# A change to a kernel

A Trainium2 kernel in Tile. Each change is traced through the code before it is run; then its result is given, and at the end why.

## The reference

~~~python
import numpy as np
import jax
import jax.numpy as jnp
def _softmax(x, axis=-1):
    return jax.nn.softmax(x, axis=axis)
def _gelu(x):
    return jax.nn.gelu(x, approximate=True)
def _silu(x):
    return jax.nn.silu(x)
def _sigmoid(x):
    return jax.nn.sigmoid(x)
def _layernorm(x, axis=-1, eps=1e-05):
    m = jnp.mean(x, axis=axis, keepdims=True)
    v = jnp.var(x, axis=axis, keepdims=True)
    return (x - m) / jnp.sqrt(v + eps)
def _scatter_add(tgt, idx, src, axis=0):
    return tgt.at[idx].add(src)
def _segment_sum(src, seg, n):
    return jax.ops.segment_sum(src, seg, n)
kernel_name = 'mk_flamingo_gated_d1_seqx_r4_b667d5'
def setup_inputs(seed: int=0):
    np.random.seed(seed)
    _w = jnp.asarray
    def _rec_inputs():
        import jax
        import jax.numpy as jnp
        _rk = jax.random.key(seed)
        x = -0.0003929 + 0.9999 * jax.random.normal(jax.random.fold_in(_rk, 1), (4, 512, 256), jnp.float32)
        _lenS = 512 - jax.random.randint(jax.random.fold_in(_rk, 7), (4,), 0, max(1, 512 // 4) + 1, jnp.int32)
        _lenS2 = 1601 - jax.random.randint(jax.random.fold_in(_rk, 8), (4,), 0, max(1, 1601 // 4) + 1, jnp.int32)
        _ctx_1024P = jax.random.normal(jax.random.fold_in(_rk, 11), (4, 16, 256), jnp.float32)
        _ctx_1024c = jax.random.dirichlet(jax.random.fold_in(_rk, 511), 0.3 * jnp.ones((16,), jnp.float32), (4, 1601))
        _ctx_1024t = jnp.einsum('bsk,bkd->bsd', _ctx_1024c, _ctx_1024P)
        _ctx_1024t = _ctx_1024t * jax.lax.rsqrt(jnp.mean(jnp.square(_ctx_1024t)) + 1e-12) * 0.953939
        ctx_1024 = -0.000514642 + 1.00011 * (_ctx_1024t + 0.3 * jax.random.normal(jax.random.fold_in(_rk, 611), (4, 1601, 256), jnp.float32))
        itok_BxS_0_511 = jax.random.randint(jax.random.fold_in(_rk, 12), (4, 512), 0, 128, jnp.int32)
        _g = jax.random.normal(jax.random.fold_in(_rk, 9001), (2, 1), jnp.float32)
        _g = jnp.sign(_g) * jnp.maximum(jnp.abs(_g), 1.0) + (_g == 0) * 1.0
        g_xattn = _g[0]
        g_ffn = _g[1]
        return (x, ctx_1024, itok_BxS_0_511, g_xattn, g_ffn)
    x, ctx_1024, itok_BxS_0_511, g_xattn, g_ffn = _rec_inputs()
    def _L0_xattn_setup():
        import jax, jax.numpy as jnp
        import numpy as np
        Q_DIM = 256
        KV_DIM = 256
        D_ATTN = 256
        N_HEADS = 16
        HDIM = D_ATTN // N_HEADS
        LOOKBACK = 3
        KW = LOOKBACK + 1
        SCALE = HDIM ** (-0.5)
        B, LQ, LKV = (4, 1024, 128)
        def _split_heads(x):
            b, l, _ = x.shape
            return x.reshape(b, l, N_HEADS, HDIM).transpose(0, 2, 1, 3)
        key = jax.random.key(seed)
        ks = jax.random.split(key, 6)
        q = jax.random.normal(ks[0], (B, LQ, Q_DIM), dtype=jnp.float32)
        kv_src = jax.random.normal(ks[1], (B, LKV, KV_DIM), dtype=jnp.float32)
        seg_id = jnp.sort(jax.random.randint(ks[2], (B, LQ), 0, LKV), axis=-1)
        Wq = jax.random.normal(ks[3], (D_ATTN, Q_DIM), dtype=jnp.float32) * Q_DIM ** (-0.5)
        Wkv = jax.random.normal(ks[4], (2 * D_ATTN, KV_DIM), dtype=jnp.float32) * KV_DIM ** (-0.5)
        Wo = jax.random.normal(ks[5], (Q_DIM, D_ATTN), dtype=jnp.float32) * D_ATTN ** (-0.5)
        return {'q': q, 'kv_src': kv_src, 'seg_id': seg_id, 'Wq': Wq, 'Wkv': Wkv, 'Wo': Wo}
    _L0_xattn_all = _L0_xattn_setup()
    _L0_xattn_in = {k: v for k, v in _L0_xattn_all.items() if k in ('Wq', 'Wkv', 'Wo')}
    del _L0_xattn_all
    def _L0_ffn_setup():
        import jax, jax.numpy as jnp
        import numpy as np
        TOP_K = 2
        key = jax.random.key(seed)
        ks = jax.random.split(key, 6)
        B, S, H, F, E = (4, 512, 256, 1024, 8)
        scale = 0.02
        x = jax.random.normal(ks[0], (B, S, H), dtype=jnp.float32)
        gate_w = jax.random.normal(ks[1], (E, H), dtype=jnp.float32) * scale
        w1 = jax.random.normal(ks[2], (E, H, F), dtype=jnp.float32) * scale
        b1 = jnp.zeros((E, F), dtype=jnp.float32)
        w2 = jax.random.normal(ks[3], (E, F, H), dtype=jnp.float32) * scale
        b2 = jnp.zeros((E, H), dtype=jnp.float32)
        return {'x': x, 'gate_w': gate_w, 'w1': w1, 'b1': b1, 'w2': w2, 'b2': b2}
    _L0_ffn_all = _L0_ffn_setup()
    _L0_ffn_in = {k: v for k, v in _L0_ffn_all.items() if k in ('gate_w', 'w1', 'b1', 'w2', 'b2')}
    del _L0_ffn_all
    return {'x': x, 'ctx_1024': ctx_1024, 'itok_BxS_0_511': itok_BxS_0_511, 'g_xattn': g_xattn, 'g_ffn': g_ffn, 'L0_xattn_Wq': _L0_xattn_in['Wq'], 'L0_xattn_Wkv': _L0_xattn_in['Wkv'], 'L0_xattn_Wo': _L0_xattn_in['Wo'], 'L0_ffn_gate_w': _L0_ffn_in['gate_w'], 'L0_ffn_w1': _L0_ffn_in['w1'], 'L0_ffn_b1': _L0_ffn_in['b1'], 'L0_ffn_w2': _L0_ffn_in['w2'], 'L0_ffn_b2': _L0_ffn_in['b2']}
def reference(x, ctx_1024, itok_BxS_0_511, g_xattn, g_ffn, L0_xattn_Wq, L0_xattn_Wkv, L0_xattn_Wo, L0_ffn_gate_w, L0_ffn_w1, L0_ffn_b1, L0_ffn_w2, L0_ffn_b2):
    import jax
    import jax.numpy as jnp
    def _L0_xattn_ref(q, kv_src, seg_id, Wq, Wkv, Wo):
        import jax, jax.numpy as jnp
        import numpy as np
        Q_DIM = 256
        KV_DIM = 256
        D_ATTN = 256
        N_HEADS = 16
        HDIM = D_ATTN // N_HEADS
        LOOKBACK = 3
        KW = LOOKBACK + 1
        SCALE = HDIM ** (-0.5)
        B, LQ, LKV = (4, 1024, 128)
        def _split_heads(x):
            b, l, _ = x.shape
            return x.reshape(b, l, N_HEADS, HDIM).transpose(0, 2, 1, 3)
        b, lq, _ = q.shape
        lkv = kv_src.shape[1]
        qh = _split_heads(q @ Wq.T)
        kv = kv_src @ Wkv.T
        k, v = jnp.split(kv, 2, axis=-1)
        kh = _split_heads(k)
        vh = _split_heads(v)
        offsets = jnp.arange(KW)
        gather = seg_id[:, :, None] - offsets
        neg_mask = gather < 0
        gc = jnp.clip(gather, 0, lkv - 1)
        b_idx = jnp.arange(b)[:, None, None]
        k_sel = kh[b_idx, :, gc].transpose(0, 3, 1, 2, 4)
        v_sel = vh[b_idx, :, gc].transpose(0, 3, 1, 2, 4)
        scores = jnp.einsum('bhqd,bhqkd->bhqk', qh, k_sel) * SCALE
        neg_inf = jnp.finfo(scores.dtype).min
        scores = jnp.where(neg_mask[:, None, :, :], neg_inf, scores)
        probs = jax.nn.softmax(scores, axis=-1)
        out = jnp.einsum('bhqk,bhqkd->bhqd', probs, v_sel)
        out = out.transpose(0, 2, 1, 3).reshape(b, lq, D_ATTN)
        return out @ Wo.T
    def _L0_ffn_ref(x, gate_w, w1, b1, w2, b2):
        import jax, jax.numpy as jnp
        import numpy as np
        TOP_K = 2
        E = gate_w.shape[0]
        gate_logits = jnp.einsum('bsh,eh->bse', x, gate_w)
        gate_probs = jax.nn.softmax(gate_logits, axis=-1)
        top_v, top_i = jax.lax.top_k(gate_probs, TOP_K)
        onehot = jax.nn.one_hot(top_i, E, dtype=x.dtype)
        comb_w = jnp.einsum('bsk,bske->bse', top_v, onehot)
        out = jnp.zeros_like(x)
        for e in range(E):
            h = jax.nn.silu(jnp.einsum('bsh,hf->bsf', x, w1[e]) + b1[e])
            y = jnp.einsum('bsf,fh->bsh', h, w2[e]) + b2[e]
            out = out + y * comb_w[..., e:e + 1]
        return out
    x = x + jnp.tanh(g_xattn[0]) * _L0_xattn_ref(_layernorm(x, axis=-1), ctx_1024, itok_BxS_0_511, L0_xattn_Wq, L0_xattn_Wkv, L0_xattn_Wo)
    x = x + jnp.tanh(g_ffn[0]) * _L0_ffn_ref(_layernorm(x, axis=-1), L0_ffn_gate_w, L0_ffn_w1, L0_ffn_b1, L0_ffn_w2, L0_ffn_b2)
    return x
_drawn_inputs = setup_inputs
def setup_inputs(seed=0):
    import zlib
    import numpy as np
    out = dict(_drawn_inputs(seed))
    spreads = {'L0_ffn_b1': (0.0, 0.8), 'L0_ffn_b2': (0.0, 0.381)}
    factors = {}
    for name, (base, spread) in spreads.items():
        noise = np.random.default_rng([zlib.crc32(name.encode()), seed]).standard_normal(out[name].shape)
        drawn = base * np.exp(spread * noise) if base else spread * noise
        out[name] = jnp.asarray(drawn.astype(out[name].dtype))
    for name, factor in factors.items():
        out[name] = (out[name] * factor).astype(out[name].dtype)
    return out
~~~

## The kernel

This version passes the check below.

~~~python
from contextlib import ExitStack
import concourse.bass as bass
import concourse.tile as tile
from concourse import mybir
from concourse.bass import ts
from concourse.masks import make_identity
from concourse._compat import with_exitstack
F32 = mybir.dt.float32
I32 = mybir.dt.int32
U32 = mybir.dt.uint32
AF = mybir.ActivationFunctionType
ALU = mybir.AluOpType
AX = mybir.AxisListType
P = 128
KW = 4
EPS = 1e-5
FMAX = 3.4028234663852886e38
@with_exitstack
def gated_xattn_moe(
    ctx: ExitStack,
    tc: tile.TileContext,
    x: bass.AP,
    kvT: bass.AP,
    seg: bass.AP,
    g_xattn: bass.AP,
    g_ffn: bass.AP,
    wq: bass.AP,
    wkv: bass.AP,
    wo: bass.AP,
    gw: bass.AP,
    w1: bass.AP,
    b1: bass.AP,
    w2: bass.AP,
    b2: bass.AP,
    out: bass.AP,
    B: int,
    LKV: int,
):
    nc = tc.nc
    NTOK, D = x.shape
    E = b2.shape[0]
    F = b1.shape[1] * P
    NT = NTOK // P
    KD = D // P
    NF = F // P
    H, HD = 16, 16
    TPB = NT // B
    GMAX = 2
    sizes = [2, 2, 1, 1, 1, 1] + [2] * ((NT - 8) // 2)
    GROUPS = [(sum(sizes[:i]), n) for i, n in enumerate(sizes)]
    EDGE = KW - 1
    LKW = LKV + 2 * EDGE
    TOPK = 2
    CAP = NTOK + P
    ROW = D + 2 * E
    NS = (NTOK * TOPK + E * (P - 1)) // P
    PE, SP = mybir.EngineType.PE, mybir.EngineType.SP
    SYNC = mybir.DependencyInfo(mybir.DependencyClass.Sync, mybir.DependencyReason.DATA)
    def surely(tiles):
        return max(0, -((E * (P - 1) - TOPK * P * tiles) // P))
    def at_most(tiles):
        return TOPK * tiles
    const = ctx.enter_context(tc.tile_pool(name="const", bufs=1))
    dram = ctx.enter_context(tc.tile_pool(name="dram", bufs=1, space=bass.MemoryType.DRAM))
    near = [dram.tile([P + EDGE, 2 * D], F32, name=f"near{b}") for b in range(B)]
    every = dram.tile([B * LKW, 2 * D], F32, name="every")
    xs = dram.tile([E * CAP + P, ROW], F32, name="xs")
    xv = x.rearrange("(t p) d -> p t d", p=P)
    ov = out[0:NTOK].rearrange("(t p) d -> p t d", p=P)
    seg_i = const.tile([P, NT], I32, name="seg_i")
    nc.sync.dma_start(out=seg_i, in_=seg)
    src0 = const.tile([P, KD, P], F32, name="src0")
    nc.sync.dma_start(out=src0, in_=kvT[:, :, EDGE : EDGE + P])
    wkv_sb = const.tile([P, KD, 2 * D], F32, name="wkv_sb")
    nc.scalar.dma_start(out=wkv_sb, in_=wkv)
    wq_sb = const.tile([P, KD, D], F32, name="wq_sb")
    wo_sb = const.tile([P, KD, D], F32, name="wo_sb")
    gates = const.tile([P, 2], F32, name="gates")
    nc.scalar.dma_start(out=wq_sb, in_=wq)
    nc.scalar.dma_start(out=gates[:, 0:1], in_=g_xattn.partition_broadcast(P))
    nc.scalar.dma_start(out=gates[:, 1:2], in_=g_ffn.partition_broadcast(P))
    x_sb = const.tile([P, NT, D], F32, name="x_sb")
    XC = 4
    for c in range(NT // XC):
        nc.sync.dma_start(out=x_sb[:, ts(c, XC), :], in_=xv[:, ts(c, XC), :])
    gw_sb = const.tile([P, KD, E], F32, name="gw_sb")
    w2_sb = const.tile([P, E * NF, D], F32, name="w2_sb")
    nc.scalar.dma_start(out=wo_sb, in_=wo)
    nc.scalar.dma_start(out=gw_sb, in_=gw)
    ident = const.tile([P, P], F32, name="ident")
    make_identity(nc, ident)
    all_one = const.tile([P, P], F32, name="all_one")
    nc.vector.memset(all_one, 1.0)
    upto = const.tile([P, P], F32, name="upto")
    nc.gpsimd.affine_select(
        out=upto,
        in_=all_one,
        pattern=[[1, P]],
        compare_op=ALU.is_gt,
        fill=0.0,
        base=0,
        channel_multiplier=-1,
    )
    lowere = const.tile([P, E, E], F32, name="lowere")
    nc.gpsimd.memset(lowere, 0.0)
    for e in range(E):
        nc.gpsimd.memset(lowere[:, e, 0 : e + 1], 1.0)
    def iota_f(name, shape, pattern, base=0, cm=0):
        t_i = const.tile(shape, I32, name=name + "_i")
        nc.gpsimd.iota(t_i, pattern=pattern, base=base, channel_multiplier=cm)
        t_f = const.tile(shape, F32, name=name)
        nc.gpsimd.tensor_copy(t_f, t_i)
        return t_f
    NJ = NTOK // P
    eid = iota_f("eid", [P, E], [[1, E]])
    ebase = iota_f("ebase", [P, E], [[CAP, E]])
    pbase = iota_f("pbase", [P, E], [[CAP, E]], cm=1)
    jfull = iota_f("jfull", [P, NJ], [[P, NJ]], base=P)
    sid = iota_f("sid", [P, NS], [[1, NS]])
    srow = iota_f("srow", [P, NS], [[P, NS]])
    tokid = const.tile([P, NT + 1], I32, name="tokid")
    nc.gpsimd.iota(tokid, pattern=[[P, NT + 1]], base=0, channel_multiplier=1)
    padrow = const.tile([P, ROW], F32, name="padrow")
    nc.gpsimd.memset(padrow, 0.0)
    nc.gpsimd.tensor_copy(
        padrow[:, D:ROW].rearrange("p (e c) -> p e c", c=2)[:, :, 1].bitcast(I32),
        tokid[:, NT : NT + 1].to_broadcast([P, E]),
    )
    zero = const.tile([P, E], F32, name="zero")
    nc.gpsimd.memset(zero, 0.0)
    entry = const.tile([P, 2, NS], F32, name="entry")
    nc.gpsimd.memset(entry[:, 0, :], 0.0)
    nc.gpsimd.memset(entry[:, 1, :], float(E * CAP))
    seg_f = const.tile([P, NT], F32, name="seg_f")
    nc.vector.tensor_copy(seg_f, seg_i)
    neg = const.tile([P, NT, KW], F32, name="neg")
    for o in range(KW):
        nc.vector.tensor_scalar(
            neg[:, :, KW - 1 - o], seg_f, float(o), -FMAX, ALU.is_lt, ALU.mult
        )
    win = const.tile([P, NT], F32, name="win")
    nc.vector.tensor_scalar(win, seg_f, 0.0, float(LKV - 1 + EDGE), ALU.max, ALU.min)
    top = const.tile([P, 1], F32, name="top")
    nc.vector.tensor_reduce(top, win, AX.X, ALU.max)
    idx_near = const.tile([P, NT], I32, name="idx_near")
    nc.vector.tensor_scalar(idx_near, win, float(P - 1), None, ALU.min)
    idx_every = const.tile([P, NT], I32, name="idx_every")
    for b in range(B):
        nc.vector.tensor_scalar(
            idx_every[:, ts(b, TPB)], win[:, ts(b, TPB)], float(b * LKW), None, ALU.add
        )
    def project(pool, psum, src, n, table, first, name):
        pkv = psum.tile([P, 2 * D], F32, tag="m", name=f"pkv_{name}")
        for k in range(KD):
            nc.tensor.matmul(
                pkv[0:n], src[:, k, 0:n], wkv_sb[:, k, :], start=(k == 0), stop=(k == KD - 1)
            )
        kv = pool.tile([P, 2 * D], F32, tag="kv", name=f"kv_{name}")
        nc.scalar.copy(kv[0:n], pkv[0:n])
        nc.sync.dma_start(out=table[first : first + n, :], in_=kv[0:n])
        return kv
    def project_near(pool, psum, src, b):
        kv = project(pool, psum, src, P, near[b], EDGE, f"near{b}")
        nc.sync.dma_start(
            out=near[b][0:EDGE, :].unsqueeze(0),
            in_=kv[0:1, :].unsqueeze(1).to_broadcast([1, EDGE, 2 * D]),
        )
    def gather(out, table, rows, idx):
        nc.gpsimd.indirect_dma_start(
            out=out.rearrange("p o d -> p (o d)"),
            out_offset=None,
            in_=bass.AP(
                tensor=table.tensor,
                offset=table.offset,
                ap=[[2 * D, rows], [1, 2 * D]],
            ),
            in_offset=bass.IndirectOffsetOnAxis(ap=idx, axis=0),
        )
    def gather_near(out, t):
        gather(out, near[t // TPB], P + EDGE, idx_near[:, t : t + 1])
    def moments(mv, x, name):
        st = stat.tile([P, 6], F32, tag="st", name=f"st_{name}")
        nc.vector.bn_stats(st, x)
        nc.vector.bn_aggr(mv, st)
    def rsqrt(pool, mv, rs, nm, n, name):
        v = pool.tile([P, n], F32, tag=f"v{n}", name=f"v_{name}")
        t = pool.tile([P, n], F32, tag=f"nt{n}", name=f"nt_{name}")
        g = nc.vector
        g.tensor_scalar(v, mv[:, :, 1], EPS, None, ALU.add)
        g.tensor_scalar(
            rs.bitcast(I32), v.bitcast(I32), -0.5, float(0x5F3759DF), ALU.mult, ALU.add
        )
        for _ in range(3):
            g.scalar_tensor_tensor(t, rs, -0.5, v, ALU.mult, ALU.mult)
            g.tensor_tensor(t, t, rs, ALU.mult)
            g.scalar_tensor_tensor(rs, t, 1.5, rs, ALU.add, ALU.mult)
        g.scalar_tensor_tensor(nm, mv[:, :, 0], -1.0, rs, ALU.mult, ALU.mult)
    mva = const.tile([P, NT, 2], F32, name="mva")
    rsa = const.tile([P, NT], F32, name="rsa")
    nma = const.tile([P, NT], F32, name="nma")
    def normalise_first(c):
        for t in range(c * XC, (c + 1) * XC):
            moments(mva[:, t, :], x_sb[:, t, :], f"a{t}")
        rsqrt(const, mva[:, ts(c, XC), :], rsa[:, ts(c, XC)], nma[:, ts(c, XC)], XC, f"a{c}")
    stat = ctx.enter_context(tc.tile_pool(name="stat", bufs=3))
    far = const.tile([1, 1], I32, name="far")
    with tc.tile_pool(
        name="ps_t", bufs=1, space=bass.MemoryType.PSUM
    ) as ps_t:
        ptop = ps_t.tile([1, P], F32, tag="ptop", name="ptop")
        nc.tensor.transpose(ptop, top, ident)
        far_f = const.tile([1, 1], F32, name="far_f")
        nc.vector.tensor_reduce(far_f, ptop, AX.X, ALU.max)
        nc.vector.tensor_copy(far, far_f)
    far_v = nc.values_load(
        far,
        min_val=0,
        max_val=LKV - 1 + EDGE,
        skip_runtime_bounds_check_because="clipped above",
    )
    def project_all():
        with tc.tile_pool(name="tab", bufs=2) as tab, tc.tile_pool(
            name="ps_t", bufs=2, space=bass.MemoryType.PSUM
        ) as ps_t:
            for b in range(B):
                for r in range(0, LKW, P):
                    n = min(P, LKW - r)
                    first = b * LKW + r
                    src = tab.tile([P, KD, P], F32, tag="src", name=f"src_{first}")
                    nc.sync.dma_start(out=src[:, :, 0:n], in_=kvT[:, :, first : first + n])
                    project(tab, ps_t, src, n, every, first, f"all{first}")
    def layers(is_near):
        with ExitStack() as inner:
            _layers(inner, is_near)
    def _layers(ctx, is_near):
        def pool(name, bufs, psum=False):
            space = {"space": bass.MemoryType.PSUM} if psum else {}
            return ctx.enter_context(tc.tile_pool(name=name, bufs=bufs, **space))
        keep = pool("keep", 1)
        gat = pool("gat", 3)
        att = pool("att", 2)
        small = pool("small", 3)
        gate = pool("gate", 2)
        ffn = pool("ffn", 3)
        ps_m = pool("ps_m", 3, True)
        ps_q = pool("ps_q", 1, True)
        ps_x = pool("ps_x", 1, True)
        ps_h = pool("ps_h", 2, True)
        ps_y = pool("ps_y", 1, True)
        tg = keep.tile([P, 2], F32, name="tg")
        nc.scalar.activation(tg, gates, AF.Tanh)
        nc.sync.dma_start(out=xs[E * CAP : E * CAP + P, :], in_=padrow)
        run = keep.tile([P, NT + 1, E], F32, name="run")
        nc.vector.memset(run[:, 0, :], 0.0)
        scatters, reads = [], []
        def scatter(rows, where):
            i = nc.gpsimd.indirect_dma_start(
                out=xs,
                out_offset=bass.IndirectOffsetOnAxis(ap=where, axis=0),
                in_=rows,
                in_offset=None,
            ).ins
            for other in scatters + reads:
                tc.declare_no_dep(i, other, reason="rows of their own")
            scatters.append(i)
        def reads_rows(i, done):
            for other in scatters[:done]:
                tc.add_manual_dep(i, other.name, SYNC, reason="rows of any scatter so far")
            for other in scatters[done:]:
                tc.declare_no_dep(i, other, reason="rows of their own")
            reads.append(i)
        gathered, ops, srcs, seen = {}, {}, {}, {}
        def rows_of(t):
            gt = gat.tile([P, KW, 2 * D], F32, tag="g", name=f"g_{t}")
            if is_near:
                gather_near(gt, t)
            else:
                gather(gt, every, B * LKW, idx_every[:, t : t + 1])
            gathered[t] = gt
        def normalise(dst, t, rs, nm):
            nc.scalar.activation(dst, x_sb[:, t, :], AF.Identity, bias=nm, scale=rs)
        def stage_in(t):
            xn = att.tile([P, D], F32, tag="xn", name=f"xn_{t}")
            normalise(xn, t, rsa[:, t : t + 1], nma[:, t : t + 1])
            px = ps_m.tile([P, KD, P], F32, tag="m", name=f"px_{t}")
            for k in range(KD):
                nc.tensor.transpose(px[:, k, :], xn[:, ts(k, P)], ident)
            xnT = att.tile([P, KD, P], F32, tag="xnT", name=f"xnT_{t}")
            nc.scalar.copy(xnT, px)
            ops[t] = xnT
        def stage_attend(t):
            xnT = ops.pop(t)
            gt = gathered.pop(t)
            pq = ps_q.tile([P, D], F32, tag="q", name=f"pq_{t}")
            for k in range(KD):
                nc.tensor.matmul(
                    pq, xnT[:, k, :], wq_sb[:, k, :], start=(k == 0), stop=(k == KD - 1)
                )
            prod = att.tile([P, KW, D], F32, tag="prod", name=f"prod_{t}")
            sc = small.tile([P, KW, H], F32, tag="sc", name=f"sc_{t}")
            seen[t] = nc.vector.tensor_tensor(
                prod, pq.unsqueeze(1).to_broadcast([P, KW, D]), gt[:, :, 0:D], ALU.mult
            ).ins
            nc.vector.tensor_reduce(
                sc.rearrange("p o h -> p (o h)"),
                prod.rearrange("p o (h d) -> p (o h) d", d=HD),
                AX.X,
                ALU.add,
            )
            nc.vector.tensor_tensor(
                sc, sc, neg[:, t, :].unsqueeze(2).to_broadcast([P, KW, H]), ALU.add
            )
            mx = small.tile([P, H], F32, tag="mx", name=f"mx_{t}")
            nc.vector.tensor_reduce(mx, sc.rearrange("p o h -> p h o"), AX.X, ALU.max)
            nc.vector.tensor_tensor(
                sc, sc, mx.unsqueeze(1).to_broadcast([P, KW, H]), ALU.subtract
            )
            ex = small.tile([P, KW, H], F32, tag="ex", name=f"ex_{t}")
            nc.scalar.activation(ex, sc, AF.Exp, scale=HD**-0.5)
            sm = small.tile([P, H], F32, tag="sm", name=f"sm_{t}")
            nc.vector.tensor_reduce(sm, ex.rearrange("p o h -> p h o"), AX.X, ALU.add)
            rc = small.tile([P, H], F32, tag="rc", name=f"rc_{t}")
            nc.vector.reciprocal(rc, sm)
            pr = small.tile([P, KW, H], F32, tag="pr", name=f"pr_{t}")
            nc.vector.tensor_tensor(
                pr, ex, rc.unsqueeze(1).to_broadcast([P, KW, H]), ALU.mult
            )
            v = att.tile([P, KW, D], F32, tag="prod", name=f"v_{t}")
            nc.vector.tensor_tensor(
                v.rearrange("p o (h d) -> p o h d", d=HD),
                gt[:, :, D : 2 * D].rearrange("p o (h d) -> p o h d", d=HD),
                pr.unsqueeze(3).to_broadcast([P, KW, H, HD]),
                ALU.mult,
            )
            nc.vector.tensor_add(v[:, 0:2, :], v[:, 0:2, :], v[:, 2:4, :])
            ao = att.tile([P, D], F32, tag="ao", name=f"ao_{t}")
            nc.vector.tensor_add(ao, v[:, 0, :], v[:, 1, :])
            ops[t] = ao
        def stage_out(t):
            ao = ops.pop(t)
            pa = ps_m.tile([P, KD, P], F32, tag="m", name=f"pa_{t}")
            for k in range(KD):
                nc.tensor.transpose(pa[:, k, :], ao[:, ts(k, P)], ident)
            aoT = att.tile([P, KD, P], F32, tag="aoT", name=f"aoT_{t}")
            nc.scalar.copy(aoT, pa)
            po = ps_m.tile([P, D], F32, tag="m", name=f"po_{t}")
            for k in range(KD):
                nc.tensor.matmul(
                    po, aoT[:, k, :], wo_sb[:, k, :], start=(k == 0), stop=(k == KD - 1)
                )
            nc.vector.scalar_tensor_tensor(
                x_sb[:, t, :], po, tg[:, 0:1], x_sb[:, t, :], ALU.mult, ALU.add
            )
        def stage_route(g):
            t0, GT = GROUPS[g]
            tiles = slice(t0, t0 + GT)
            stores.append(nc.sync.dma_start(out=ov[:, tiles, :], in_=x_sb[:, tiles, :]).ins)
            mv = stat.tile([P, GMAX, 2], F32, tag="mv", name=f"mv_{g}")[:, 0:GT, :]
            rs = stat.tile([P, GMAX], F32, tag="rs", name=f"rs_{g}")[:, 0:GT]
            nm = stat.tile([P, GMAX], F32, tag="nm", name=f"nm_{g}")[:, 0:GT]
            for j in range(GT):
                moments(mv[:, j, :], x_sb[:, t0 + j, :], f"b{t0 + j}")
            rsqrt(stat, mv, rs, nm, GT, f"b{g}")
            row = gate.tile([P, GMAX, ROW], F32, tag="rows", name=f"rows_{g}", bufs=3)[:, 0:GT]
            row_meta = row[:, :, D:ROW].rearrange("p t (e c) -> p t e c", c=2)
            nc.gpsimd.tensor_copy(
                row_meta[:, :, :, 1].bitcast(I32),
                tokid[:, tiles].unsqueeze(2).to_broadcast([P, GT, E]),
            )
            lg = gate.tile([P, GMAX, E], F32, tag="lg", name=f"lg_{g}")[:, 0:GT]
            best = gate.tile([P, GMAX, E], F32, tag="best", name=f"best_{g}")[:, 0:GT]
            which = gate.tile([P, GMAX, E], U32, tag="which", name=f"which_{g}")[:, 0:GT]
            for j in range(GT):
                t = t0 + j
                xn = row[:, j, 0:D]
                normalise(xn, t, rs[:, j : j + 1], nm[:, j : j + 1])
                px = ps_m.tile([P, KD, P], F32, tag="m", name=f"px2_{t}")
                for k in range(KD):
                    nc.tensor.transpose(px[:, k, :], xn[:, ts(k, P)], ident)
                xT = att.tile([P, KD, P], F32, tag="xT", name=f"xT_{t}")
                nc.scalar.copy(xT, px)
                pl = ps_m.tile([P, E], F32, tag="m", name=f"pl_{t}")
                for k in range(KD):
                    nc.tensor.matmul(
                        pl, xT[:, k, :], gw_sb[:, k, :], start=(k == 0), stop=(k == KD - 1)
                    )
                nc.vector.tensor_copy(lg[:, j, :], pl)
                nc.vector.max(best[:, j, :], lg[:, j, :])
                nc.vector.max_index(which[:, j, :], best[:, j, :], lg[:, j, :])
            ex = gate.tile([P, GMAX, E], F32, tag="exg", name=f"exg_{g}")[:, 0:GT]
            nc.vector.tensor_tensor(
                ex, lg, best[:, :, 0:1].to_broadcast([P, GT, E]), ALU.subtract
            )
            nc.scalar.activation(ex, ex, AF.Exp)
            gs = gate.tile([P, GMAX], F32, tag="gs", name=f"gs_{g}")[:, 0:GT]
            nc.vector.tensor_reduce(gs, ex, AX.X, ALU.add)
            nc.vector.reciprocal(gs, gs)
            nc.vector.scalar_tensor_tensor(
                row_meta[:, :, :, 0],
                ex,
                tg[:, 1:2],
                gs.unsqueeze(2).to_broadcast([P, GT, E]),
                ALU.mult,
                ALU.mult,
            )
            which_f = gate.tile([P, GMAX, TOPK], F32, tag="which_f", name=f"which_f_{g}")[:, 0:GT]
            nc.vector.tensor_copy(which_f, which[:, :, 0:TOPK])
            hot = gate.tile([P, GMAX, TOPK, E], F32, tag="hot", name=f"hot_{g}")[:, 0:GT]
            for c in range(TOPK):
                nc.vector.tensor_tensor(
                    hot[:, :, c, :],
                    which_f[:, :, c : c + 1].to_broadcast([P, GT, E]),
                    eid.unsqueeze(1).to_broadcast([P, GT, E]),
                    ALU.is_equal,
                )
            pick = gate.tile([P, GMAX, E], F32, tag="pick", name=f"pick_{g}")[:, 0:GT]
            nc.vector.tensor_add(pick, hot[:, :, 0, :], hot[:, :, 1, :])
            for j in range(GT):
                t = t0 + j
                nc.vector.tensor_add(run[:, t + 1, :], run[:, t, :], pick[:, j, :])
            pp = ps_m.tile([P, GT * E], F32, tag="m", name=f"pp_{g}")
            nc.tensor.matmul(
                pp, upto, pick.rearrange("p t e -> p (t e)"), start=True, stop=False
            )
            nc.tensor.matmul(
                pp,
                all_one,
                run[:, tiles, :].rearrange("p t e -> p (t e)"),
                start=False,
                stop=True,
            )
            place = gate.tile([P, GMAX, E], F32, tag="place", name=f"place_{g}")[:, 0:GT]
            nc.vector.tensor_tensor(
                place,
                pp.rearrange("p (t e) -> p t e", e=E),
                ebase.unsqueeze(1).to_broadcast([P, GT, E]),
                ALU.add,
            )
            nc.vector.tensor_tensor(
                hot, hot, place.unsqueeze(2).to_broadcast([P, GT, TOPK, E]), ALU.mult
            )
            pos = gate.tile([P, GMAX, TOPK], I32, tag="pos", name=f"pos_{g}")[:, 0:GT]
            pos_f = gate.tile([P, GMAX, TOPK], F32, tag="pos_f", name=f"pos_f_{g}")[:, 0:GT]
            nc.vector.tensor_reduce(pos_f, hot, AX.X, ALU.add)
            nc.vector.tensor_copy(pos, pos_f)
            for j in range(GT):
                for c in range(TOPK):
                    scatter(row[:, j, :], pos[:, j, c : c + 1])
        tail = {"full": zero, "end": zero[:, 0:1], "n": 0}
        cnt = {}
        def count(tiles):
            pn = ps_m.tile([P, E], F32, tag="m", name=f"pn_{tiles}")
            nc.tensor.matmul(pn, all_one, run[:, tiles, :], start=True, stop=True)
            c = gate.tile([P, E], F32, tag="cnt", name=f"cnt_{tiles}")
            nc.vector.tensor_copy(c, pn)
            return c
        def enqueue(new, first, lo, hi, name):
            upb = gate.tile([P, E, E], F32, tag="upb", name=f"upb_{name}")
            nc.vector.tensor_tensor(
                upb, lowere, new.unsqueeze(1).to_broadcast([P, E, E]), ALU.mult
            )
            ends = gate.tile([P, E], F32, tag="ends", name=f"ends_{name}", bufs=3)
            nc.vector.tensor_reduce(ends, upb, AX.X, ALU.add)
            nc.vector.tensor_scalar(ends, ends, tail["end"], None, ALU.add)
            base = gate.tile([P, E], F32, tag="base", name=f"base_{name}")
            nc.vector.tensor_tensor(base, first, ends, ALU.subtract)
            nc.vector.tensor_tensor(base, base, new, ALU.add)
            nc.vector.scalar_tensor_tensor(base, base, float(P), ebase, ALU.mult, ALU.add)
            step = gate.tile([P, E - 1], F32, tag="step", name=f"step_{name}")
            nc.vector.tensor_tensor(step, base[:, 1:E], base[:, 0 : E - 1], ALU.subtract)
            W = hi - lo
            past = gate.tile([P, W, E - 1], F32, tag="past", name=f"past_{name}")
            nc.vector.tensor_tensor(
                past,
                ends[:, 0 : E - 1].unsqueeze(1).to_broadcast([P, W, E - 1]),
                sid[:, lo:hi].unsqueeze(2).to_broadcast([P, W, E - 1]),
                ALU.is_le,
            )
            val = gate.tile([P, 2, W], F32, tag="val", name=f"val_{name}")
            nc.vector.tensor_reduce(val[:, 0, :], past, AX.X, ALU.add)
            nc.vector.tensor_tensor(
                past, past, step.unsqueeze(1).to_broadcast([P, W, E - 1]), ALU.mult
            )
            nc.vector.tensor_reduce(val[:, 1, :], past, AX.X, ALU.add)
            nc.vector.scalar_tensor_tensor(
                val[:, 1, :], val[:, 1, :], base[:, 0:1], srow[:, lo:hi], ALU.add, ALU.add
            )
            ge = gate.tile([P, W], F32, tag="ge", name=f"ge_{name}")
            nc.vector.tensor_scalar(ge, sid[:, lo:hi], tail["end"], None, ALU.is_ge)
            ok = gate.tile([P, W], I32, tag="ok", name=f"ok_{name}")
            nc.vector.scalar_tensor_tensor(
                ok, sid[:, lo:hi], ends[:, E - 1 : E], ge, ALU.is_lt, ALU.mult
            )
            nc.vector.copy_predicated(
                entry[:, :, lo:hi], ok.unsqueeze(1).to_broadcast([P, 2, W]), val
            )
            tail["end"] = ends[:, E - 1 : E]
        ready = []
        done = []
        stores = []
        def publish(upto_block, name):
            lo = tail["n"]
            n = upto_block - lo
            if n <= 0:
                return
            blk = gate.tile([P, 2, n], I32, tag="blk", name=f"blk_{name}", bufs=4)
            nc.vector.tensor_copy(blk, entry[:, :, lo:upto_block])
            for i in range(n):
                ready.append((lo + i, blk, i))
                done.append((len(scatters), len(stores)))
            tail["n"] = upto_block
        def queue(tiles, before):
            c = count(tiles)
            over = gate.tile([P, E, NJ], F32, tag="over", name=f"over_{tiles}")
            nc.vector.tensor_tensor(
                over,
                c.unsqueeze(2).to_broadcast([P, E, NJ]),
                jfull.unsqueeze(1).to_broadcast([P, E, NJ]),
                ALU.is_ge,
            )
            full = gate.tile([P, E], F32, tag="full", name=f"full_{tiles}", bufs=3)
            nc.vector.tensor_reduce(full, over, AX.X, ALU.add)
            new = gate.tile([P, E], F32, tag="new", name=f"new_{tiles}")
            nc.vector.tensor_tensor(new, full, tail["full"], ALU.subtract)
            enqueue(new, tail["full"], surely(before), at_most(tiles), f"{tiles}")
            tail["full"] = full
            if tiles < NT:
                publish(surely(tiles), f"{tiles}")
                return
            publish(surely(tiles), f"{tiles}")
            left = gate.tile([P, E], F32, tag="left", name="left")
            nc.vector.scalar_tensor_tensor(left, full, float(P), c, ALU.mult, ALU.is_lt)
            enqueue(left, full, surely(tiles), NS, "last")
            pad_f = gate.tile([P, E], F32, tag="pad_f", name="pad_f")
            nc.vector.tensor_add(pad_f, c, pbase)
            pad = gate.tile([P, E], I32, tag="pad", name="pad")
            nc.vector.tensor_copy(pad, pad_f)
            for e in range(E):
                scatter(padrow, pad[:, e : e + 1])
            publish(NS, "last")
        why = "entries name experts and rows of their regions"
        def fetch(s, blk, i):
            be_v = nc.values_load(
                blk[0:1, 0, i : i + 1],
                engines=[SP],
                min_val=0,
                max_val=E - 1,
                skip_runtime_bounds_check_because=why,
            )
            br_v = nc.values_load(
                blk[0:1, 1, i : i + 1],
                engines=[SP],
                min_val=0,
                max_val=E * CAP,
                skip_runtime_bounds_check_because=why,
            )
            w1s = ffn.tile([P, KD, F], F32, tag="w1s", name=f"w1s_{s}")
            nc.sync.dma_start(
                out=w1s.rearrange("p k f -> p (k f)"), in_=w1[bass.ds(be_v * P, P), :]
            )
            xg = ffn.tile([P, D], F32, tag="xg", name=f"xg_{s}")
            reads_rows(nc.sync.dma_start(out=xg, in_=xs[bass.ds(br_v, P), 0:D]).ins, done[s][0])
            b1s = ffn.tile([P, NF], F32, tag="b1s", name=f"b1s_{s}")
            nc.sync.dma_start(out=b1s, in_=b1[bass.ds(be_v * P, P), :])
            ms = ffn.tile([P, 2], F32, tag="ms", name=f"ms_{s}", bufs=6)
            reads_rows(
                nc.sync.dma_start(
                    out=ms, in_=xs[bass.ds(br_v, P), bass.ds(be_v * 2 + D, 2)]
                ).ins,
                done[s][0],
            )
            b2s = ffn.tile([P, D], F32, tag="b2s", name=f"b2s_{s}")
            nc.sync.dma_start(out=b2s, in_=b2[bass.ds(be_v, 1), :].to_broadcast([P, D]))
            return w1s, xg, b1s, ms, b2s
        def turn(s, xg):
            px = ps_x.tile([P, KD, P], F32, tag="x", name=f"pxg_{s}")
            for k in range(KD):
                nc.tensor.transpose(px[:, k, :], xg[:, ts(k, P)], ident)
            xgT = ffn.tile([P, KD, P], F32, tag="xgT", name=f"xgT_{s}")
            nc.vector.tensor_copy(xgT, px)
            return xgT
        def up(s, xgT, w1s, b1s):
            hT = ffn.tile([P, NF, P], F32, tag="hT", name=f"hT_{s}", bufs=2)
            HF = NF // 2
            for half in range(2):
                ph = ps_h.tile([P, HF, P], F32, tag="h", name=f"ph_{s}_{half}")
                for i in range(HF):
                    f = half * HF + i
                    for k in range(KD):
                        nc.tensor.matmul(
                            ph[:, i, :],
                            w1s[:, k, ts(f, P)],
                            xgT[:, k, :],
                            start=(k == 0),
                            stop=(k == KD - 1),
                        )
                for i in range(HF):
                    f = half * HF + i
                    nc.scalar.activation(
                        hT[:, f, :], ph[:, i, :], AF.Silu, bias=b1s[:, f : f + 1]
                    )
            return hT
        def down(s, hT, ms, b2s, blk, i):
            be_v = nc.values_load(
                blk[0:1, 0, i : i + 1],
                engines=[PE],
                min_val=0,
                max_val=E - 1,
                skip_runtime_bounds_check_because=why,
            )
            py = ps_y.tile([P, D], F32, tag="y", name=f"py_{s}")
            for f in range(NF):
                nc.tensor.matmul(
                    py,
                    hT[:, f, :],
                    w2_sb[:, bass.ds(be_v * NF + f, 1), :].rearrange("p o d -> p (o d)"),
                    start=(f == 0),
                    stop=(f == NF - 1),
                )
            yw = ffn.tile([P, D], F32, tag="yw", name=f"yw_{s}", bufs=3)
            nc.vector.tensor_add(yw, py, b2s)
            nc.vector.tensor_scalar(yw, yw, ms[:, 0:1], None, ALU.mult)
            acc = nc.gpsimd.indirect_dma_start(
                out=out,
                out_offset=bass.IndirectOffsetOnAxis(ap=ms[:, 1:2].bitcast(I32), axis=0),
                in_=yw,
                in_offset=None,
                compute_op=ALU.add,
            ).ins
            for other in stores[done[s][1] :]:
                tc.declare_no_dep(acc, other, reason="tokens of later tiles")
        LOOK = 2
        fetched, turned, pending = {}, {}, []
        def block(s):
            for a in range(s, min(s + LOOK, len(ready))):
                if a not in fetched:
                    fetched[a] = fetch(*ready[a])
            if s not in turned:
                turned[s] = turn(s, fetched[s][1])
            w1s, xg, b1s, ms, b2s = fetched[s]
            hT = up(s, turned.pop(s), w1s, b1s)
            if s + 1 in fetched:
                turned[s + 1] = turn(s + 1, fetched[s + 1][1])
            finish()
            pending.append((s, hT, ms, b2s) + ready[s][1:])
        def finish():
            if pending:
                down(*pending.pop())
        AHEAD = 2
        if is_near:
            project_near(att, ps_m, src0, 0)
            for b in range(1, B):
                src = att.tile([P, KD, P], F32, tag="src", name=f"src_{b}", bufs=B - 1)
                nc.sync.dma_start(
                    out=src, in_=kvT[:, :, b * LKW + EDGE : b * LKW + EDGE + P]
                )
                srcs[b] = src
        normalise_first(0)
        ends = {first + n: g for g, (first, n) in enumerate(GROUPS)}
        for t in range(AHEAD):
            rows_of(t)
        stage_in(0)
        before = 0
        for i in range(NT + 1):
            if i + AHEAD < NT:
                rows_of(i + AHEAD)
            if i >= 1:
                stage_out(i - 1)
            if i + 1 < NT:
                stage_in(i + 1)
            if i in ends:
                stage_route(ends[i])
                if surely(i):
                    queue(i, before)
                    before = i
            if i < NT:
                stage_attend(i)
            if i < E // 2:
                for e in (2 * i, 2 * i + 1):
                    load = nc.sync.dma_start(out=w2_sb[:, ts(e, NF), :], in_=w2[ts(e, P), :])
                    tc.add_manual_dep(load.ins, seen[i].name, SYNC, reason="after its rows")
            if i + 1 < NT // XC:
                normalise_first(i + 1)
            if is_near and i == 0:
                for b in range(1, B):
                    project_near(att, ps_m, srcs[b], b)
        s = 0
        while s < NS:
            block(s)
            s += 1
        finish()
    with tc.If(far_v < P, preferred_fallthrough_block=True) as cmp:
        layers(True)
    with cmp.Else():
        project_all()
        layers(False)
_INS = ["x", "kvT", "seg", "g_xattn", "g_ffn", "wq", "wkv", "wo", "gw", "w1", "b1", "w2", "b2"]
def kernel(
    x,
    ctx_1024,
    itok_BxS_0_511,
    g_xattn,
    g_ffn,
    L0_xattn_Wq,
    L0_xattn_Wkv,
    L0_xattn_Wo,
    L0_ffn_gate_w,
    L0_ffn_w1,
    L0_ffn_b1,
    L0_ffn_w2,
    L0_ffn_b2,
):
    import numpy as np
    import concourse.bacc as bacc
    from concourse.bass_utils import run_bass_kernel_spmd
    x = np.asarray(x)
    kv_src = np.asarray(ctx_1024)
    B, S, D = x.shape
    LKV = kv_src.shape[1]
    def by_input(w):
        w = np.asarray(w)
        return w.T.reshape(-1, P, w.shape[0]).transpose(1, 0, 2)
    b1 = np.asarray(L0_ffn_b1)
    E = b1.shape[0]
    def by_row(w):
        w = np.asarray(w)
        return w.reshape(E, -1, P, w.shape[2]).transpose(0, 2, 1, 3).reshape(E * P, -1)
    kv_src = np.pad(kv_src, ((0, 0), (KW - 1, KW - 1), (0, 0)), mode="edge")
    data = {
        "x": x.reshape(B * S, D),
        "kvT": kv_src.reshape(B * kv_src.shape[1], -1, P).transpose(2, 1, 0),
        "seg": np.asarray(itok_BxS_0_511).reshape(-1, P).T,
        "g_xattn": np.asarray(g_xattn),
        "g_ffn": np.asarray(g_ffn),
        "wq": by_input(L0_xattn_Wq),
        "wkv": by_input(L0_xattn_Wkv),
        "wo": by_input(L0_xattn_Wo),
        "gw": by_input(L0_ffn_gate_w),
        "w1": by_row(L0_ffn_w1),
        "b1": b1.reshape(E, -1, P).transpose(0, 2, 1).reshape(E * P, -1),
        "w2": by_row(L0_ffn_w2),
        "b2": np.asarray(L0_ffn_b2),
    }
    nc = bacc.Bacc("TRN2", target_bir_lowering=False, num_devices=1)
    arrays, args = {}, []
    for name in _INS:
        a = np.ascontiguousarray(data[name])
        arrays[f"in_{name}"] = a
        args.append(
            nc.dram_tensor(f"in_{name}", a.shape, mybir.dt.from_np(a.dtype), kind="ExternalInput").ap()
        )
    args.append(nc.dram_tensor("out", (B * S + P, D), F32, kind="ExternalOutput").ap())
    with tile.TileContext(nc) as tc:
        gated_xattn_moe(tc, *args, B, LKV)
    r = run_bass_kernel_spmd(nc, [arrays], core_ids=[0])
    return r.results[0]["out"][: B * S].reshape(B, S, D)
~~~

## The check

Each version is built for the chip and then run in the instruction-level simulator with its race detector on. The run must end, and the outputs must be finite and agree with the reference within bounds. A version can fail by a data race, a semaphore race, a deadlock, NaN or inf, wrong values, a read of memory that it has not written, or a refusal by the build. The simulator fills memory that was never written with NaN and refuses most reads of bytes that still belong to an earlier tile. Tile gives a tile its slot at its first write; tiles of one tag take their slots in the order in which the code first writes them, while other ready work may be reordered; a deadlock over slots is found when the kernel is built. The race detector takes semaphore waits and drains, with what follows from them, as order. Queue order serves between TensorE's matmuls and transposes, except in the row-tile case below; on another engine it does not order a compute instruction's write after an earlier compute instruction's read, whatever the distance. It also counts as data races, when nothing orders them, two engines on one PSUM bank and 32-partition quadrant, reads included; two matmuls from different row tiles of one tiling mode into one bank and quadrant; and two Pool instructions in which different Q7 cores both read or both write the same 16 partitions, the cores being counted from each operand's start partition. A wait on an engine's compute instruction covers its earlier compute instructions. Most reads of SBUF or PSUM bytes last written under another tensor's name are refused, padding included.

## Change 1, to the kernel above

~~~diff
--- before.py
+++ after.py
@@ -187,9 +187,7 @@
         t = pool.tile([P, n], F32, tag=f"nt{n}", name=f"nt_{name}")
         g = nc.vector
         g.tensor_scalar(v, mv[:, :, 1], EPS, None, ALU.add)
-        g.tensor_scalar(
-            rs.bitcast(I32), v.bitcast(I32), -0.5, float(0x5F3759DF), ALU.mult, ALU.add
-        )
+        nc.gpsimd.tensor_tensor(rs, v, all_one[:, 0:n], ALU.pow)
         for _ in range(3):
             g.scalar_tensor_tensor(t, rs, -0.5, v, ALU.mult, ALU.mult)
             g.tensor_tensor(t, t, rs, ALU.mult)
~~~

### Trace

1. The diff has one hunk, in `rsqrt`. It removes the VectorE `tensor_scalar` that wrote `rs.bitcast(I32)` from the bits of `v` with `0x5F3759DF`. It adds `nc.gpsimd.tensor_tensor(rs, v, all_one[:, 0:n], ALU.pow)`. The buffers touched are `rs` (`rsa[:, ts(c, XC)]`, or the `rs` tag of `stat`), `v` (tag `v{n}`) and `all_one`. No PSUM bank, tag, shape or explicit semaphore changes. n is 4 from `normalise_first`, and 1 or 2 from `stage_route`.

2. Are the new operands written before they are read? `v` is written by `g.tensor_scalar(v, mv[:, :, 1], EPS, None, ALU.add)` on the line before. `all_one` is `[P, P]`, filled by `nc.vector.memset(all_one, 1.0)` near the start, so columns 0:4 exist under that name. `rs` is only written here. This closes with the memset line.

3. Is the engine allowed these memories? All three operands are SBUF tiles of F32, starting at partition 0. The Trainium skill states that GpSimd has no PSUM access; `mv`, `v` and `rs` are not PSUM. It does not say whether the `pow` operation is accepted by a GpSimd two-tensor instruction, so a small chance of refusal stays open.

4. Can the engine change cause a race? The chain is now VectorE writes `v`, Pool reads `v` and writes `rs`, VectorE reads `rs` in `g.scalar_tensor_tensor(t, rs, -0.5, v, ...)`. These are tile accesses, and Tile generates the cross-engine waits from them. Pool neighbours such as `tensor_copy` into `row_meta` write other bytes, and each core works on its own 16 partitions with every operand starting at partition 0. With tag `v4` in `const` at one slot, the chunk c=1 write of `v` must also follow the Pool read of c=0; the tile release depends on all accessors, the Pool instruction included. No cycle arises, since that Pool read needs only earlier VectorE work.

5. What value does the new line give? The second operand is 1.0 everywhere, so `pow` gives v to the power 1, which is v. If the operands were taken in the reverse order, the value would be 1 to the power v, which is 1. The starting point wanted by the following loop is about v to the power -0.5. So the question is whether three Newton steps repair it.

6. The loop computes rs = rs·(1.5 - 0.5·v·rs²). With u = sqrt(v)·rs the exact target is u = 1 and each step is u(1.5 - 0.5u²). The start is u = v^1.5.
   For v = 1.1: 1.154, 0.963, 0.998, about 1.000. Good.
   For v = 0.8: 0.716, 0.890, 0.983, 0.9996. Good.
   For v = 1.3: 1.482, 0.595, 0.787, 0.937. Six per cent low.
   For v = 1.4: 1.657, 0.212, 0.313, 0.454. Less than half.
   For v = 1.5: 1.837, -0.344, -0.496, -0.683. The sign is flipped.
   For v = 1.8: 2.415, -3.42, about 14.9, about -1600. Divergent.

7. Which v occur? In the first norm, `x` is close to standard normal with 256 entries per row, so v is near 1 with spread about 0.09. Most rows come out well and only the upper tail is off.

8. In the second norm, `stage_out` has added `po` times `tg[:, 0:1]`. The reference forces |g| to at least 1, so tanh is at least 0.76 in size. The attention output averages four value rows of about unit variance, whose mixtures share a mean, so its variance is roughly 0.4 to 0.6. That puts typical v near 1.25 to 1.5, with 2048 rows spread around it and some probably near 1.8. Many rows then fall where `rs` is tens of per cent low, negative or divergent.

9. Does the error reach the output? `nm` is built from the same `rs`, and `normalise(xn, t, ...)` writes the row scattered to the experts and used for the gate logits. A negative scale reverses the logits, so `max_index` picks other experts. Rows with large |rs| drive `up` and `down` to large outputs. Is NaN first? The exponent is taken after the maximum is subtracted, and a value such as u = -1600 stays far from the F32 limit; nothing printed forces an infinity.

10. The reversed-operand reading of step 5 starts at u = sqrt(v), which converges for v near 1.4 (1.183, 0.946, 0.996, 1.000). That would pass, but the printed operand order puts `v` first, as in `base[:, 1:E], base[:, 0 : E - 1], ALU.subtract` where the first is the left operand. Step 6 therefore holds.

11. Ordering and memory close; the fault is numeric. An exponent of 1 starts the iteration at v, and the second norm's variances lie where three steps do not recover. The forecast is finite outputs that differ from the reference. A refusal of `pow` at the build is the lesser possibility.

Verdict before the run: it gives wrong values (chance of passing: 6 in 100).

### Result

The version gave wrong values.

~~~text
output 0 (4, 512, 256): relative error 7.790e+01 (under 2e-2 is asked for); farthest at (3, 206, 203): 15600.51953125 for -0.9582077860832214
~~~

## Trying a fix

Steps 5, 6 and 8 found it: `all_one[:, 0:n]` as exponent starts `rs` at v, so the iteration in `rsqrt` fails. That explains 15600.51953125 for -0.9582077860832214 and error 7.790e+01. The repair must supply exponent -0.5, keeping the Pool `pow`.

~~~diff
--- before.py
+++ after.py
@@ -92,4 +92,6 @@
     all_one = const.tile([P, P], F32, name="all_one")
     nc.vector.memset(all_one, 1.0)
+    neg_half = const.tile([P, 4], F32, name="neg_half")
+    nc.vector.memset(neg_half, -0.5)
     upto = const.tile([P, P], F32, name="upto")
     nc.gpsimd.affine_select(
@@ -188,5 +190,5 @@
         g = nc.vector
         g.tensor_scalar(v, mv[:, :, 1], EPS, None, ALU.add)
-        nc.gpsimd.tensor_tensor(rs, v, all_one[:, 0:n], ALU.pow)
+        nc.gpsimd.tensor_tensor(rs, v, neg_half[:, 0:n], ALU.pow)
         for _ in range(3):
             g.scalar_tensor_tensor(t, rs, -0.5, v, ALU.mult, ALU.mult)
~~~

The start becomes v to the power -0.5, the fixed point of the loop, so the three steps only polish it. The largest n is 4, which `neg_half` covers, and its memset precedes every read. The new tile holds 16 bytes of data per partition. The build already took the Pool `pow`, and the handoffs between engines stay as they were; a reversed operand order or a tight SBUF total is the remaining risk. Chance of passing: 95 in 100.

The patched version passed the check.

The pass confirms that exponent -0.5 from `neg_half` cures the fault with the Pool `pow` kept, and that the 16 bytes per partition of data fit. It does not show how many of the three Newton steps are still needed, and the patched version was not run on a chip. The patch adds one constant tile with its memset and gives up no part of the change. Both callers of `rsqrt` get the new seed from the one line, so no other place needs mending.

## Why change 1 failed

The rule that decides the case is the arithmetic of the loop in `rsqrt`: a fixed count of three steps, u becoming u(1.5 - 0.5u²), recovers only from a start near enough to u = 1.

Before the change, the seed with `0x5F3759DF` on `rs.bitcast(I32)` put u near 1 for every v. A chip computing the power of the failing version would be harmed too, because the code's formula is wrong (not run there).

The trace in hindsight. The forecast of finite wrong values was right. Step 6 decided it: its six sequences recount correctly, within rounding. Step 8 carried it to the second norm on an estimate, "roughly 0.4 to 0.6", which no run shows, though the size of the error agrees with divergent rows. Step 9's path through the scattered row fits it as well, but the message names no norm.

The first result settles step 3's doubt, since the build accepted `pow`, and step 9's, since finite wrong values were reported rather than NaN. The pass supports step 10's operand order: reversed, the patched line would raise -0.5 to the power v, which is not a real number for the fractional v of these rows. Step 10's "That would pass" rests on v near 1.4 alone and no run tests it: at v = 2 the reversed start u = 1.414 would still be about two per cent low after three steps (0.707, 0.884, 0.981).

To carry over. When a change replaces the seed of a fixed-count Newton loop, put the real exponent and operands into it and iterate over the input range of every caller, the later norm included, not only near 1.
